# A change to a kernel

A Trainium2 kernel in raw Bass. Each change is traced through the code before it is run; then its result is given, and at the end why.

## The inputs

The reference program's inputs, by name, type and shape:

~~~text
x: float32 [128, 128, 128]
adj: float32 [128, 128]
L0_gnn_Wg0: float32 [128, 128]
L0_gnn_bg0: float32 [128]
L0_gnn_Wg1: float32 [128, 128]
L0_gnn_bg1: float32 [128]
L0_gnn_Wih: float32 [4, 512, 128]
L0_gnn_Whh: float32 [4, 512, 128]
L0_gnn_bih: float32 [4, 512]
L0_gnn_bhh: float32 [4, 512]
L1_gnn_W1: float32 [128, 128]
L1_gnn_b1: float32 [128]
L1_gnn_W2: float32 [128, 128]
L1_gnn_b2: float32 [128]
L2_gnn_W1: float32 [256, 128]
L2_gnn_b1: float32 [256]
L2_gnn_g1: float32 [256]
L2_gnn_be1: float32 [256]
L2_gnn_W2: float32 [128, 256]
L2_gnn_b2: float32 [128]
L2_gnn_g2: float32 [128]
L2_gnn_be2: float32 [128]
L3_gnn_W1: float32 [128, 256]
L3_gnn_W2: float32 [256, 512]
L3_gnn_W3: float32 [512, 128]
~~~

## The kernel

This version passes the check below. Parts that the changes do not touch are left out, as marked.

~~~python
from contextlib import ExitStack
import concourse.bass as bass
from concourse import mybir
P = 128
ALU = mybir.AluOpType
ACT = mybir.ActivationFunctionType
F32 = mybir.dt.float32
AX_X = mybir.AxisListType.X
ds = bass.ds
class Tools:
    def __init__(self, nc, ctx, stage):
        self.nc, self.ctx, self.stage = nc, ctx, stage
    def sb(self, name, shape, dt=F32):
        return self.ctx.enter_context(self.nc.sbuf_tensor(f"{self.stage}_{name}", shape, dt))
    def psum(self, name, shape):
        return self.ctx.enter_context(self.nc.psum_tensor(f"{self.stage}_{name}", shape, F32))
    def sem(self, name):
        return self.ctx.enter_context(self.nc.semaphore(f"{self.stage}_{name}"))
def constants(nc, keep):
    t = Tools(nc, keep, "constant")
    c = {
        "ident": t.sb("ident", [P, P]),
# ... lines 23 to 27 left out
def graph_stage(nc, c, keep, load):
    t = Tools(nc, keep, "graph")
    g = {n: t.sb(n, [P, P]) for n in ("adj", "adjT", "lap", "a_hatT", "weightT")}
    g["row_sum_bias"] = t.sb("row_sum_bias", [P, P])
    with ExitStack() as ctx:
# ... lines 33 to 36 left out
        ps = t.psum("ps_rows", [P, 2, 512])
# ... lines 38 to 44 left out
        chain = t.sem("graph_chain")
# ... lines 46 to 53 left out
        def _(pool):
            nc.gpsimd.memset(c["ident"][:], 0.0).then_inc(ones_set, 1)
# ... lines 56 to 59 left out
            nc.gpsimd.affine_select(out=c["ident"][:], in_=c["ident"][:], compare_op=ALU.not_equal, fill=1.0,
# ... lines 61 to 73 left out
        def _(dve):
            n_links = [0]
            def link(ins):
                n_links[0] += 1
                ins.then_inc(chain, 1)
                dve.wait_ge(chain, n_links[0])
            dve.wait_ge(loaded, 48)
            dve.wait_ge(ident_set, 1)
            link(nc.vector.tensor_reduce(small[:, 0:1], g["adj"][:], AX_X, ALU.add))
            link(nc.vector.tensor_reduce(small[:, 1:2], g["adjT"][:], AX_X, ALU.add))
            link(nc.vector.tensor_tensor(sums[:], g["adj"][:], c["ident"][:], ALU.mult))
            link(nc.vector.tensor_reduce(small[:, 2:3], sums[:], AX_X, ALU.add))
            link(nc.vector.tensor_tensor(small[:, 3:4], small[:, 0:1], small[:, 1:2], ALU.add))
            link(nc.vector.tensor_tensor(small[:, 4:5], small[:, 3:4], small[:, 2:3], ALU.subtract))
            link(nc.vector.tensor_scalar(small[:, 5:6], small[:, 4:5], 0.0, None, ALU.is_gt))
            link(nc.vector.tensor_scalar(small[:, 6:7], small[:, 4:5], 1e-37, None, ALU.max))
            nc.vector.tensor_scalar(small[:, 7:8], small[:, 4:5], 1.0, None, ALU.add).then_inc(degrees, 1)
            link(nc.vector.tensor_tensor(sums[:], g["adj"][:], g["adjT"][:], ALU.add))
            link(nc.vector.tensor_scalar(sums[:], sums[:], -0.5, None, ALU.mult))
            link(nc.vector.scalar_tensor_tensor(g["lap"][:], c["ident"][:], small[:, 4:5], sums[:], ALU.mult, ALU.add))
            link(nc.vector.tensor_tensor(g["a_hatT"][:], g["adjT"][:], c["ident"][:], ALU.add))
            link(nc.vector.tensor_tensor(g["weightT"][:], g["adjT"][:], g["adjT"][:], ALU.mult))
            dve.wait_ge(pooled, 1)
            link(nc.vector.tensor_tensor(small[:, 10:11], small[:, 8:9], small[:, 5:6], ALU.mult))
            link(nc.vector.tensor_scalar(diag_scale[:, 0, :], c["ident"][:], small[:, 10:11], None, ALU.mult))
            nc.vector.tensor_scalar(diag_scale[:, 1, :], c["ident"][:], small[:, 9:10], None, ALU.mult).then_inc(diag_ready, 1)
            dve.wait_ge(rows_ready, 1)
            link(nc.vector.scalar_tensor_tensor(g["lap"][:], g["lap"][:], small[:, 10:11], ps[:, 0, 0:P], ALU.mult, ALU.mult))
            link(nc.vector.scalar_tensor_tensor(g["a_hatT"][:], g["a_hatT"][:], small[:, 9:10], ps[:, 0, P:2 * P], ALU.mult, ALU.mult))
            dve.wait_ge(rows_ready, 2)
            link(nc.vector.tensor_scalar(g["row_sum_bias"][:], ps[:, 1, 0:P], b0[:, 0:1], None, ALU.mult))
    return g
def eigen_stage(nc, c, lap, basis, basisT):
    GRID = 64
    ROUNDS = 3
    CHUNK = 16
    with ExitStack() as keep:
        t = Tools(nc, keep, "eigen")
        qT = t.sb("qT", [P, P])
# ... lines 113 to 216 stand in the diff
        t = Tools(nc, ctx, "tridiagonal")
        work = t.sb("work", [P, P])
        work2 = t.sb("work2", [P, P])
        dB = t.sb("diagonal_rows", [P, P])
        eB = t.sb("off_diagonal_rows", [P, P + 1])
        e2n = t.sb("minus_off_squared", [P, P])
        dS = t.sb("diagonal_scaled", [P, P])
        above = t.sb("super_diagonal", [P, P])
        grid = t.sb("grid", [P, GRID])
        lamg = t.sb("grid_values", [P, GRID])
        term = t.sb("next_term", [P, GRID])
        term2 = t.sb("magnitudes", [P, GRID])
        twist = t.sb("twist", [P, P])
        cut = t.sb("cuts", [P, 2, P // 16 - 1])
        weights = t.sb("merge_weights", [P, P // 16 - 1])
        poly = t.sb("polynomials", [P, CHUNK + 2, GRID])
        sign = t.sb("signs", [P, CHUNK + 1, GRID])
        agree = t.sb("agreements", [P, CHUNK, GRID])
        count = t.sb("count", [P, 2, GRID])
        s = t.sb("bracket_scalars", [P, 32])
        dd = t.sb("both_diagonals", [P, P, 2])
        ee = t.sb("both_off_squared", [P, P, 2])
        X = t.sb("shifted_diagonals", [P, P, 2])
        D = t.sb("pivots", [P, P, 2])
        R = t.sb("pivot_reciprocals", [P, P, 2])
        pair = t.sb("pair", [P, 2])
        Zt = t.sb("vectorsT", [P, P])
        Z = t.sb("vectors", [P, P])
        pr = t.psum("ps_tri", [P, 4, P])
        pz = t.psum("ps_z", [P, 512])[:, 0:P]
        pu = t.psum("ps_basis", [P, 4, P])
        set_up = t.sem("bracket_constants_set")
        bands_ready = t.sem("bands_ready")
        rows_ready = t.sem("band_rows_ready")
        chunk_ready = t.sem("polynomials_ready")
        signs_ready = t.sem("signs_ready")
        norm2_ready = t.sem("vector_norm2_ready")
# ... lines 254 to 261 left out
        chain = t.sem("tridiagonal_chain")
# ... lines 263 to 266 left out
        def _(pool):
            nc.gpsimd.memset(above[:], 0.0).then_inc(set_up, 1)
            nc.gpsimd.iota(IDX2, pattern=[[0, 1]], base=-P, channel_multiplier=2,
                           allow_small_or_imprecise_dtypes=True).then_inc(set_up, 1)
            nc.gpsimd.iota(grid[:], pattern=[[1, GRID]], base=1, channel_multiplier=0,
                           allow_small_or_imprecise_dtypes=True).then_inc(set_up, 1)
            for n, w in enumerate((1.0, 8.0, 1.0, 64.0, 1.0, 8.0, 1.0)):
                nc.gpsimd.memset(weights[:, n:n + 1], w).then_inc(set_up, 1)
            pool.wait_ge(set_up, 10)
            nc.gpsimd.affine_select(out=above[:], in_=above[:], compare_op=ALU.not_equal, fill=1.0,
                                    base=1, pattern=[[-1, P]], channel_multiplier=1).then_inc(set_up, 1)
            nc.gpsimd.memset(agree[:], 0.0).then_inc(agreed, 1)
            pool.wait_ge(agreed, 1)
            with pool.Fori(0, ROUNDS * CHUNKS) as q:
# ... lines 281 to 284 left out
            pool.wait_ge(norm2_ready, 1)
            nc.gpsimd.tensor_tensor(RN, NN, c["neg_half"][:, 0:1], ALU.pow).then_inc(root_ready, 1)
        @block.tensor
        def _(pe):
# ... lines 289 to 292 left out
            nc.tensor.transpose(pz, Zt[:], c["ident"][:]).then_inc(z_ready, 1)
            pe.wait_ge(z_copied, 1)
            nc.tensor.matmul(pu[:, 0, :], qT[:], Z[:], start=True, stop=True)
            nc.tensor.matmul(pu[:, 1, :], Z[:], qT[:], start=True, stop=True).then_inc(u_ready, 1)
        @block.scalar
        def _(act):
            with act.Fori(0, ROUNDS * CHUNKS) as q:
                act.wait_ge(agreed, q + 1)
                act.wait_ge(chunk_ready, q + 1)
                nc.scalar.activation(sign[:], poly[:, 1:CHUNK + 2, :], ACT.Sign).then_inc(signs_ready, 1)
        @block.vector
        def _(dve):
            n_links = [0]
            def link(ins):
                n_links[0] += 1
                ins.then_inc(chain, 1)
                dve.wait_ge(chain, n_links[0])
            V = nc.vector
            dve.wait_ge(set_up, 11)
            link(V.tensor_tensor(work[:], lap[:], c["ident"][:], ALU.mult))
            V.tensor_tensor(work2[:], lap[:], above[:], ALU.mult).then_inc(bands_ready, 1)
# ... lines 314 to 320 left out
            link(V.tensor_tensor(work2[:], dB[:], work[:], ALU.subtract))
# ... lines 322 to 324 left out
            link(V.tensor_tensor(W, HI, LO, ALU.subtract))
            link(V.tensor_scalar(W, W, 1e-30, None, ALU.max))
            link(V.reciprocal(SC, W))
            link(V.tensor_scalar(SC, SC, 8.0, None, ALU.mult))
            link(V.tensor_scalar(dS[:], dB[:], LO, SC, ALU.subtract, ALU.mult))
# ... lines 330 to 338 left out
            with dve.Fori(0, ROUNDS) as r:
                n = [0]
                def link_round(ins):
                    n[0] += 1
                    ins.then_inc(chain, 1)
                    dve.wait_ge(chain, r * LINKS_ROUND + base + n[0])
# ... lines 345 to 348 left out
                for q in range(CHUNKS):
                    for i in range(CHUNK):
                        at = q * CHUNK + i
                        link_round(V.scalar_tensor_tensor(term[:], lamg[:], dS[:, at:at + 1], poly[:, i + 1, :],
                                                          ALU.subtract, ALU.mult))
                        ins = V.scalar_tensor_tensor(poly[:, i + 2, :], poly[:, i, :], e2n[:, at:at + 1], term[:],
                                                     ALU.mult, ALU.add)
                        if i < CHUNK - 1:
                            link_round(ins)
                        else:
                            ins.then_inc(chunk_ready, 1)
# ... lines 360 to 367 left out
                    link_round(V.reciprocal(term[:], term[:]))
# ... lines 369 to 380 left out
                assert n[0] == LINKS_ROUND
            n_links[0] = base + ROUNDS * LINKS_ROUND
            link(V.tensor_scalar(CNT, STEP, 0.5 * (GRID + 1), LAM, ALU.mult, ALU.add))
            link(V.reciprocal(W, SC))
# ... lines 385 to 392 left out
            with dve.Fori(0, 2) as w:
                n = [0]
                def link_pass(ins):
                    n[0] += 1
                    ins.then_inc(chain, 1)
                    dve.wait_ge(chain, w * LINKS_PASS + base2 + n[0])
                link_pass(V.tensor_scalar(X[:], dd[:], LAM, 1e-30, ALU.subtract, ALU.add))
                link_pass(V.tensor_copy(D[:, 0, :], X[:, 0, :]))
                link_pass(V.reciprocal(R[:, 0, :], D[:, 0, :]))
                for i in range(P - 1):
                    link_pass(V.tensor_tensor(pair[:], ee[:, i + 1, :], R[:, i, :], ALU.mult))
                    link_pass(V.tensor_tensor(D[:, i + 1, :], X[:, i + 1, :], pair[:], ALU.subtract))
                    link_pass(V.reciprocal(R[:, i + 1, :], D[:, i + 1, :]))
                link_pass(V.tensor_tensor(work[:], D[:, :, 0], D[:, ::-1, 1], ALU.add))
                link_pass(V.tensor_tensor(work[:], work[:], X[:, :, 0], ALU.subtract))
# ... lines 408 to 419 left out
                link_pass(V.tensor_tensor(Zt[:], Zt[:], twist[:], ALU.subtract))
                link_pass(V.tensor_tensor(work[:], Zt[:], Zt[:], ALU.mult))
                link_pass(V.tensor_reduce(NN, work[:], AX_X, ALU.add))
                V.reciprocal(COR, NN).then_inc(corrected, 1)
# ... lines 424 to 427 left out
                assert n[0] == LINKS_PASS, (n[0], LINKS_PASS)
            n_links[0] = base2 + 2 * LINKS_PASS
            V.tensor_scalar(DMAX, dB[:, 0:1], 1.0, None, ALU.mult).then_inc(norm2_ready, 1)
# ... lines 431 to 434 left out
            link(V.tensor_scalar(cut[:, 0, :], ec, 0.0, 2.0, ALU.is_ge, ALU.mult))
            link(V.scalar_tensor_tensor(cut[:, 0, :], cut[:, 0, :], 1.0, Zt[:, 16:P:16], ALU.subtract, ALU.mult))
# ... lines 437 to 444 left out
            link(V.scalar_tensor_tensor(cut[:, 0, :], cut[:, 0, :], 1.0, cut[:, 1, :], ALU.subtract, ALU.mult))
            link(V.tensor_tensor(cut[:, 0, :], cut[:, 0, :], weights[:], ALU.mult))
            link(V.tensor_reduce(SGN, cut[:, 0, :], AX_X, ALU.add))
            link(V.tensor_scalar(CNT, Zt[:, 0:1], 0.0, 0.5, ALU.is_ge, ALU.mult))
            link(V.tensor_tensor(SGN, SGN, CNT, ALU.add))
            link(V.tensor_scalar(SGN, SGN, 0.25, None, ALU.subtract))
            link(V.tensor_scalar(SGN, SGN, 0.0, 2.0, ALU.is_ge, ALU.mult))
            link(V.tensor_scalar(SGN, SGN, 1.0, None, ALU.subtract))
# ... lines 453 to 458 left out
class Steps:
    def __init__(self, sem, names):
        self.sem, self.names = sem, list(names)
        self.n, self.emitted = len(self.names), 0
        assert len(set(self.names)) == self.n
    def done(self, ins, name):
        assert self.names[self.emitted] == name, (self.names[self.emitted], name)
        self.emitted += 1
        ins.then_inc(self.sem, 1)
# ... lines 468 to 486 left out
        steps, step = readers[tiles.names[k - BANKS]]
# ... lines 488 to 490 left out
        steps, step = readers[tiles.names[last]]
        pe.wait_ge(steps.sem, steps.after_last(i, step))
NORM_DVE = ("sum", "mean", "centre", "square_sum", "variance", "normed")
def norm_vector(nc, dve, i, x, out, squares, stat, combined, activated, rooted, tag=""):
    V = nc.vector
    def own(s, name):
        dve.wait_ge(combined[s].sem, combined[s].after(i, name + tag))
    for s in S:
        combined[s].done(V.tensor_reduce(stat[s][:, 0, :], x[s], AX_X, ALU.add), "sum" + tag)
    for s in S:
        own(s, "sum")
        combined[s].done(V.tensor_scalar(stat[s][:, 0, :], stat[s][:, 0, :], 1.0 / P, None, ALU.mult), "mean" + tag)
    for s in S:
        own(s, "mean")
        combined[s].done(V.tensor_tensor(out[s][:], x[s], stat[s][:, 0, :].unsqueeze(2).to_broadcast([P, GROUP, P]),
                                         ALU.subtract), "centre" + tag)
# ... lines 507 to 509 left out
    for s in S:
        own(s, "square_sum")
        combined[s].done(V.tensor_scalar(stat[s][:, 1, :], stat[s][:, 1, :], 1.0 / P, EPS, ALU.mult, ALU.add),
                         "variance" + tag)
    for s in S:
        dve.wait_ge(rooted[s].sem, rooted[s].after(i, "root" + tag))
        combined[s].done(V.scalar_tensor_tensor(out[s][:], out[s][:], 0.0,
                                                stat[s][:, 2, :].unsqueeze(2).to_broadcast([P, GROUP, P]),
# ... lines 518 to 527 left out
def group_of(X, i, s):
    return X[:, ds(i * (GROUP * len(S)) + s * GROUP, GROUP), :]
def half_of(X, i, s, h):
    return X[:, ds(i * (GROUP * len(S)) + s * GROUP + h * HALF, HALF), :]
def as_graphs(tile):
    return tile.rearrange("p (b n) -> p b n", n=P)
def layer0_stage(nc, c, X, g, load):
    with ExitStack() as ctx:
# ... lines 536 to 538 left out
        bias, bias_hh = t.sb("gate_bias", [P, 16]), t.sb("gate_bias_hh", [P, 16])
# ... lines 540 to 551 left out
        bank = [[t.psum(f"bank{s}{n}", [P, 512]) for n in range(BANKS)] for s in S]
# ... lines 553 to 562 left out
        tiles += [("back", h) for h in range(2)]
        acts = ["square"] + [(k, h) for k in ("copy", "relu0", "relu1") for h in range(2)]
        dves = list(NORM_DVE) + [(k, h) for k in ("bias0", "bias1") for h in range(2)]
        for step in lstm:
# ... lines 567 to 577 left out
        for s in S:
            r = {name: (activated[s], name) for name in tiles if name[0] == "gate"}
            for h in range(2):
# ... lines 581 to 584 left out
                r["back", h] = combined[s], ("add", h)
# ... lines 586 to 591 left out
        def _(sp):
            for dst, src in ((w_ih[:], load["w_ihT"]), (w_hh[:], load["w_hhT"]), (bias[:], load["b_ih"]),
# ... lines 594 to 597 left out
        def _(pool):
            with pool.Fori(0, ITERATIONS) as i:
                norm_pool(nc, pool, i, c, stat, combined, rooted)
        @block.tensor
        def _(pe):
            MM = nc.tensor.matmul
            pe.wait_ge(loaded, 7 * 16)
            with pe.Fori(0, ITERATIONS) as i:
                for s in S:
                    pe.wait_ge(combined[s].sem, combined[s].after(i, "normed"))
                    for h in range(2):
                        wait_for_bank(pe, i, tile_ready[s], ("agg0", h), reader[s])
                        for b in range(HALF):
                            mm = MM(tile(s, ("agg0", h))[:, b * P:(b + 1) * P], H[s][:, h * HALF + b, :],
                                    g["adjT"][:], start=True, stop=True)
                        tile_ready[s].done(mm, ("agg0", h))
                for s in S:
                    for h in range(2):
                        wait_for_bank(pe, i, tile_ready[s], ("lin0", h), reader[s])
                        pe.wait_ge(activated[s].sem, activated[s].after(i, ("copy", h)))
                        tile_ready[s].done(MM(tile(s, ("lin0", h))[:], wg0[:], G[s][:, h * HALF:(h + 1) * HALF, :],
                                              start=True, stop=True), ("lin0", h))
                for s in S:
                    for h in range(2):
                        wait_for_bank(pe, i, tile_ready[s], ("lin1", h), reader[s])
                        pe.wait_ge(activated[s].sem, activated[s].after(i, ("relu0", h)))
                        for b in range(HALF):
                            mm = MM(tile(s, ("lin1", h))[:, b * P:(b + 1) * P], M[s][:, h * HALF + b, :], wg1[:],
                                    start=True, stop=True)
                        tile_ready[s].done(mm, ("lin1", h))
                for s in S:
                    for h in range(2):
                        wait_for_bank(pe, i, tile_ready[s], ("agg1", h), reader[s])
                        pe.wait_ge(combined[s].sem, combined[s].after(i, ("bias1", h)))
                        for b in range(HALF):
                            mm = MM(tile(s, ("agg1", h))[:, b * P:(b + 1) * P], G[s][:, h * HALF + b, :],
                                    g["adjT"][:], start=True, stop=True)
                        tile_ready[s].done(mm, ("agg1", h))
                for n, step in enumerate(lstm):
                    p, j, h = step
                    for s in S:
# ... lines 639 to 644 left out
                        for q in gates_of(j):
# ... lines 646 to 648 left out
                            mm = MM(out, w_ih[:, p - 1, q * P:(q + 1) * P], x, start=True, stop=(j == 0))
                            if j:
                                mm = MM(out, w_hh[:, p - 1, q * P:(q + 1) * P], state[s][:, 0:columns_of(p)],
                                        start=False, stop=True)
                            tile_ready[s].done(mm, name)
                for s in S:
                    pe.wait_ge(combined[s].sem, combined[s].after(i, ("state", *lstm[-1])))
                    for h in range(2):
                        wait_for_bank(pe, i, tile_ready[s], ("back", h), reader[s])
                        for b in range(HALF):
                            mm = nc.tensor.transpose(tile(s, ("back", h))[:, b * P:(b + 1) * P],
                                                     F[s][:, h * HALF + b, :], c["ident"][:])
                        tile_ready[s].done(mm, ("back", h))
        @block.scalar
        def _(act):
# ... lines 664 to 667 left out
            with act.Fori(0, ITERATIONS) as i:
                norm_scalar(nc, act, i, H, G, combined, activated)
                for s in S:
                    for h in range(2):
                        wait_tile(i, s, ("agg0", h))
                        activated[s].done(A(G[s][:, h * HALF:(h + 1) * HALF, :], as_graphs(tile(s, ("agg0", h))[:]),
                                            ACT.Copy), ("copy", h))
# ... lines 675 to 684 left out
                for step in lstm:
                    p, j, h = step
                    n = columns_of(p)
                    for s in S:
                        for q in gates_of(j):
# ... lines 690 to 694 left out
                            activated[s].done(A(gate[s][:, q, 0:n], tile(s, ("gate", *step, q))[:, 0:n],
                                                ACT.Tanh if q == 2 else ACT.Sigmoid, bias=bias[:, k:k + 1]),
# ... lines 697 to 701 left out
        def _(dve):
# ... lines 703 to 708 left out
            V.tensor_tensor(bias[:], bias[:], bias_hh[:], ALU.add).then_inc(prepared, 1)
            with dve.Fori(0, ITERATIONS) as i:
                norm_vector(nc, dve, i, [group_of(X, i, s) for s in S], H, G, stat, combined, activated, rooted)
                for s in S:
                    for h in range(2):
                        wait_tile(i, s, ("lin0", h))
                        combined[s].done(V.tensor_tensor(
                            M[s][:, h * HALF:(h + 1) * HALF, :], as_graphs(tile(s, ("lin0", h))[:]),
                            g["row_sum_bias"][:].unsqueeze(1).to_broadcast([P, HALF, P]), ALU.add), ("bias0", h))
                for s in S:
                    for h in range(2):
                        wait_tile(i, s, ("lin1", h))
                        combined[s].done(V.tensor_tensor(
                            G[s][:, h * HALF:(h + 1) * HALF, :], as_graphs(tile(s, ("lin1", h))[:]),
                            bg1[:].unsqueeze(1).to_broadcast([P, HALF, P]), ALU.add), ("bias1", h))
# ... lines 724 to 752 left out
                for s in S:
                    for h in range(2):
                        wait_tile(i, s, ("back", h))
                        x = half_of(X, i, s, h)
                        combined[s].done(V.tensor_tensor(x, x, as_graphs(tile(s, ("back", h))[:]), ALU.add), ("add", h))
# ... lines 758 to 760 left out
def layer1_stage(nc, c, X, Y, stats, g, basis, basisT, load):
    with ExitStack() as ctx:
# ... lines 763 to 770 left out
        bank = [[t.psum(f"bank{s}{n}", [P, 512]) for n in range(BANKS)] for s in S]
# ... lines 772 to 776 left out
        dves = list(NORM_DVE) + [(k, h) for k in ("bias", "add") for h in range(2)]
# ... lines 778 to 782 left out
        for s in S:
            r = {}
            for h in range(2):
                r["to_basis", h] = activated[s], ("copy", h)
                r["lin1", h] = activated[s], ("relu", h)
                r["lin2", h] = combined[s], ("bias", h)
# ... lines 789 to 804 left out
        def _(pool):
            with pool.Fori(0, ITERATIONS) as i:
# ... lines 807 to 809 left out
        def _(pe):
            MM = nc.tensor.matmul
            pe.wait_ge(loaded, 5 * 16)
            with pe.Fori(0, ITERATIONS) as i:
# ... lines 814 to 816 left out
                for s in S:
                    pe.wait_ge(combined[s].sem, combined[s].after(i, "normed"))
                    for h in range(2):
                        out = start(s, ("to_basis", h))
                        for b in range(HALF):
                            mm = MM(out[:, b * P:(b + 1) * P], H[s][:, h * HALF + b, :], basis[:], start=True, stop=True)
                        tile_ready[s].done(mm, ("to_basis", h))
                for s in S:
                    for h in range(2):
                        out = start(s, ("lin1", h))
                        pe.wait_ge(activated[s].sem, activated[s].after(i, ("copy", h)))
                        tile_ready[s].done(MM(out[:], w1[:], G[s][:, h * HALF:(h + 1) * HALF, :], start=True, stop=True),
                                           ("lin1", h))
                for s in S:
                    for h in range(2):
                        out = start(s, ("lin2", h))
                        pe.wait_ge(activated[s].sem, activated[s].after(i, ("relu", h)))
                        for b in range(HALF):
                            mm = MM(out[:, b * P:(b + 1) * P], M[s][:, h * HALF + b, :], w2[:], start=True, stop=True)
                        tile_ready[s].done(mm, ("lin2", h))
                for s in S:
                    for h in range(2):
                        out = start(s, ("from_basis", h))
                        pe.wait_ge(combined[s].sem, combined[s].after(i, ("bias", h)))
                        tile_ready[s].done(MM(out[:], basisT[:], G[s][:, h * HALF:(h + 1) * HALF, :],
                                              start=True, stop=True), ("from_basis", h))
                for s in S:
                    pe.wait_ge(combined[s].sem, combined[s].after(i, "normed_next"))
                    for h in range(2):
                        out = start(s, ("agg", h))
                        for b in range(HALF):
                            mm = MM(out[:, b * P:(b + 1) * P], H[s][:, h * HALF + b, :], g["a_hatT"][:],
                                    start=True, stop=True)
                        tile_ready[s].done(mm, ("agg", h))
                for s in S:
                    for h in range(2):
                        pe.wait_ge(activated[s].sem, activated[s].after(i, ("keep", h)))
                        for f in range(2):
                            out = start(s, ("batch", h, f))
                            tile_ready[s].done(MM(out[:], w1_next[:, f * P:(f + 1) * P], half_of(Y, i, s, h),
                                                  start=True, stop=True), ("batch", h, f))
        @block.scalar
        def _(act):
# ... lines 860 to 863 left out
            with act.Fori(0, ITERATIONS) as i:
                norm_scalar(nc, act, i, H, G, combined, activated)
                for s in S:
                    for h in range(2):
                        wait_tile(i, s, ("to_basis", h))
                        activated[s].done(A(G[s][:, h * HALF:(h + 1) * HALF, :], as_graphs(tile(s, ("to_basis", h))[:]),
                                            ACT.Copy), ("copy", h))
                for s in S:
                    for h in range(2):
                        wait_tile(i, s, ("lin1", h))
                        activated[s].done(A(M[s][:, h * HALF:(h + 1) * HALF, :], as_graphs(tile(s, ("lin1", h))[:]),
                                            ACT.Relu, bias=b1[:, 0:1]), ("relu", h))
                norm_scalar(nc, act, i, H, G, combined, activated, "_next")
                for s in S:
                    for h in range(2):
                        wait_tile(i, s, ("agg", h))
                        activated[s].done(A(half_of(Y, i, s, h), as_graphs(tile(s, ("agg", h))[:]), ACT.Copy),
                                          ("keep", h))
        @block.vector
        def _(dve):
# ... lines 884 to 887 left out
            with dve.Fori(0, ITERATIONS) as i:
                groups = [group_of(X, i, s) for s in S]
                norm_vector(nc, dve, i, groups, H, G, stat, combined, activated, rooted)
                for s in S:
                    for h in range(2):
                        wait_tile(i, s, ("lin2", h))
                        combined[s].done(V.tensor_tensor(
                            G[s][:, h * HALF:(h + 1) * HALF, :], as_graphs(tile(s, ("lin2", h))[:]),
                            b2[:].unsqueeze(1).to_broadcast([P, HALF, P]), ALU.add), ("bias", h))
# ... lines 897 to 903 left out
                    dve.wait_ge(combined[s].sem, combined[s].after(i, ("add", 1)))
                    V.memset(stat[s][:, 2, :], 0.0)
                norm_vector(nc, dve, i, groups, H, G, stat, combined, activated, rooted, "_next")
                for s in S:
                    for h in range(2):
                        for f in range(2):
                            wait_tile(i, s, ("batch", h, f))
                            combined[s].done(V.bn_stats(stats[:, f, ds(i * 4 + s * 2 + h, 1), :],
                                                        tile(s, ("batch", h, f))[:]), ("stats", h, f))
def layer2_stage(nc, c, Y, stats, stats_out, load):
    with ExitStack() as ctx:
# ... lines 915 to 919 left out
        mean, root, scale, offset = (t.sb(n, [P, 2]) for n in ("mean", "root", "scale", "offset"))
        R = [t.sb(f"hidden{s}", [P, 2, GROUP, P]) for s in S]
        bank = [[t.psum(f"bank{s}{n}", [P, 512]) for n in range(BANKS)] for s in S]
        credit = t.sb("credit", [P, 8])
        tiles = [("lin1", h, f) for h in range(2) for f in range(2)] + [("lin2", h) for h in range(2)]
        acts = [("relu", h, f) for h in range(2) for f in range(2)] + [("bias", h) for h in range(2)]
        dves = [("stats", h) for h in range(2)]
        tile_ready, activated, combined, _ = stream_sems(t, tiles, acts, dves, ["none"])
        loaded, chain = t.sem("weights_loaded"), t.sem("chain")
        variance_ready, root_ready, scaled = t.sem("variance_ready"), t.sem("root_ready"), t.sem("scale_ready")
        reader = []
        for s in S:
            r = {("lin1", h, f): (activated[s], ("relu", h, f)) for h in range(2) for f in range(2)}
            r |= {("lin2", h): (activated[s], ("bias", h)) for h in range(2)}
# ... lines 934 to 949 left out
        def _(pe):
            MM = nc.tensor.matmul
            pe.wait_ge(loaded, 6 * 16)
            with pe.Fori(0, ITERATIONS) as i:
                for s in S:
                    for h in range(2):
                        for f in range(2):
                            wait_for_bank(pe, i, tile_ready[s], ("lin1", h, f), reader[s])
                            tile_ready[s].done(MM(tile(s, ("lin1", h, f))[:], w1[:, f * P:(f + 1) * P],
                                                  half_of(Y, i, s, h), start=True, stop=True), ("lin1", h, f))
                for s in S:
                    for h in range(2):
                        wait_for_bank(pe, i, tile_ready[s], ("lin2", h), reader[s])
                        for f in range(2):
                            pe.wait_ge(activated[s].sem, activated[s].after(i, ("relu", h, f)))
                            mm = MM(tile(s, ("lin2", h))[:], w2[:, f, :], R[s][:, f, h * HALF:(h + 1) * HALF, :],
# ... lines 966 to 968 left out
        def _(act):
            A = nc.scalar.activation
            act.wait_ge(scaled, 1)
            with act.Fori(0, ITERATIONS) as i:
                for s in S:
                    for h in range(2):
                        for f in range(2):
                            act.wait_ge(tile_ready[s].sem, tile_ready[s].after(i, ("lin1", h, f)))
                            activated[s].done(A(R[s][:, f, h * HALF:(h + 1) * HALF, :],
                                                as_graphs(tile(s, ("lin1", h, f))[:]), ACT.Relu,
                                                bias=offset[:, f:f + 1], scale=scale[:, f:f + 1]), ("relu", h, f))
                for s in S:
                    for h in range(2):
                        act.wait_ge(tile_ready[s].sem, tile_ready[s].after(i, ("lin2", h)))
                        activated[s].done(A(half_of(Y, i, s, h), as_graphs(tile(s, ("lin2", h))[:]), ACT.Identity,
                                            bias=b2[:, 0:1]), ("bias", h))
        @block.vector
        def _(dve):
            V = nc.vector
            n_links = [0]
            def link(ins):
                n_links[0] += 1
                ins.then_inc(chain, 1)
                dve.wait_ge(chain, n_links[0])
# ... lines 993 to 998 left out
            link(V.tensor_tensor(scale[:], root[:], g1[:], ALU.mult))
            link(V.tensor_tensor(mean[:], b1[:], mean[:], ALU.subtract))
            link(V.tensor_tensor(mean[:], mean[:], scale[:], ALU.mult))
            V.tensor_tensor(offset[:], mean[:], be1[:], ALU.add).then_inc(scaled, 1)
            with dve.Fori(0, ITERATIONS) as i:
                for s in S:
                    for h in range(2):
                        dve.wait_ge(activated[s].sem, activated[s].after(i, ("bias", h)))
                        combined[s].done(V.bn_stats(stats_out[:, ds(i * 4 + s * 2 + h, 1), :],
                                                    half_of(Y, i, s, h).rearrange("p b n -> p (b n)")), ("stats", h))
def layer3_stage(nc, c, X, Y, stats_out, g, load, out):
    with ExitStack() as ctx:
# ... lines 1011 to 1013 left out
        mv, root, scale, offset = (t.sb(n, [P, k]) for n, k in (("mean_variance", 2), ("root", 1), ("scale", 1),
# ... lines 1015 to 1022 left out
        bank = [[t.psum(f"bank{s}{n}", [P, 512]) for n in range(BANKS)] for s in S]
        credit = t.sb("credit", [P, 8])
        tiles = [("back", h) for h in range(2)] + [("agg1", h) for h in range(2)]
# ... lines 1026 to 1034 left out
        loaded, chain = t.sem("weights_loaded"), t.sem("chain")
# ... lines 1036 to 1038 left out
        for s in S:
            r = {}
            for h in range(2):
                r["back", h] = combined[s], ("residual", h)
# ... lines 1043 to 1056 left out
        def _(sp):
# ... lines 1058 to 1062 left out
            with sp.Fori(0, ITERATIONS) as i:
                for h in range(2):
                    for s in S:
                        sp.wait_ge(combined[s].sem, combined[s].after(i, ("add", h)))
# ... lines 1067 to 1069 left out
        def _(pool):
            pool.wait_ge(variance_ready, 1)
            nc.gpsimd.tensor_tensor(root[:], root[:], c["neg_half"][:, 0:1], ALU.pow).then_inc(root_ready, 1)
            with pool.Fori(0, ITERATIONS) as i:
                norm_pool(nc, pool, i, c, stat, combined, rooted)
        @block.tensor
        def _(pe):
            MM = nc.tensor.matmul
            pe.wait_ge(loaded, 5 * 16)
            with pe.Fori(0, ITERATIONS) as i:
# ... lines 1080 to 1082 left out
                for s in S:
                    for h in range(2):
                        to = start(s, ("back", h))
                        pe.wait_ge(activated[s].sem, activated[s].after(i, ("bn", h)))
                        for b in range(HALF):
                            mm = nc.tensor.transpose(to[:, b * P:(b + 1) * P], G[s][:, h * HALF + b, :], c["ident"][:])
                        tile_ready[s].done(mm, ("back", h))
                for s in S:
                    pe.wait_ge(combined[s].sem, combined[s].after(i, "normed"))
                    for h in range(2):
                        to = start(s, ("agg1", h))
                        for b in range(HALF):
                            mm = MM(to[:, b * P:(b + 1) * P], H[s][:, h * HALF + b, :], g["weightT"][:],
                                    start=True, stop=True)
                        tile_ready[s].done(mm, ("agg1", h))
                for h in range(2):
                    for s in S:
                        pe.wait_ge(activated[s].sem, activated[s].after(i, ("copy1", h)))
                        for n in range(2):
                            to = start(s, ("lin1", h, n))
                            for b in range(2):
                                mm = MM(to[:, b * 2 * P:(b + 1) * 2 * P], G[s][:, h * HALF + n * 2 + b, :], w1[:],
                                        start=True, stop=True)
                            tile_ready[s].done(mm, ("lin1", h, n))
                    for s in S:
                        pe.wait_ge(activated[s].sem, activated[s].after(i, ("relu1", h, 1)))
                        for f in range(2):
                            to = start(s, ("agg2", h, f))
                            for b in range(HALF):
                                mm = MM(to[:, b * P:(b + 1) * P], N1[s][:, b, f * P:(f + 1) * P], g["weightT"][:],
                                        start=True, stop=True)
                            tile_ready[s].done(mm, ("agg2", h, f))
                    for s in S:
                        pe.wait_ge(activated[s].sem, activated[s].after(i, ("copy2", h, 1)))
                        for m in range(4):
                            to = start(s, ("lin2", h, m))
                            for k in range(2):
                                mm = MM(to[:], w2[:, k, m * P:(m + 1) * P], T2[s][:, k, :, :],
                                        start=(k == 0), stop=(k == 1))
                            tile_ready[s].done(mm, ("lin2", h, m))
                    for s in S:
                        pe.wait_ge(activated[s].sem, activated[s].after(i, ("relu2", h, 3)))
                        to = start(s, ("lin3", h))
                        for b in range(HALF):
                            for m in range(4):
                                mm = MM(to[:, b * P:(b + 1) * P], R[s][:, m, b, :], w3[:, m, :],
                                        start=(m == 0), stop=(m == 3))
                        tile_ready[s].done(mm, ("lin3", h))
                    for s in S:
                        to = start(s, ("agg3", h))
                        pe.wait_ge(combined[s].sem, combined[s].after(i, ("copy3", h)))
                        tile_ready[s].done(MM(to[:], g["weightT"][:], V3[s][:], start=True, stop=True), ("agg3", h))
        @block.scalar
        def _(act):
# ... lines 1137 to 1140 left out
            with act.Fori(0, ITERATIONS) as i:
                for s in S:
                    for h in range(2):
                        if h == 0:
                            act.wait_ge(tile_ready[s].sem, tile_ready[s].after_last(i, ("agg3", 1)))
                        activated[s].done(A(G[s][:, h * HALF:(h + 1) * HALF, :], half_of(Y, i, s, h), ACT.Identity,
                                            bias=offset[:, 0:1], scale=scale[:, 0:1]), ("bn", h))
                for s in S:
                    act.wait_ge(tile_ready[s].sem, tile_ready[s].after(i, ("back", 1)))
                norm_scalar(nc, act, i, H, G, combined, activated)
                for s in S:
                    for h in range(2):
                        wait_tile(i, s, ("agg1", h))
                        activated[s].done(A(G[s][:, h * HALF:(h + 1) * HALF, :], as_graphs(tile(s, ("agg1", h))[:]),
                                            ACT.Copy), ("copy1", h))
                for h in range(2):
# ... lines 1157 to 1162 left out
                    for s in S:
                        for f in range(2):
                            wait_tile(i, s, ("agg2", h, f))
                            activated[s].done(A(T2[s][:, f, :, :], as_graphs(tile(s, ("agg2", h, f))[:]), ACT.Copy),
# ... lines 1167 to 1173 left out
        def _(dve):
            V = nc.vector
            n_links = [0]
            def link(ins):
                n_links[0] += 1
                ins.then_inc(chain, 1)
                dve.wait_ge(chain, n_links[0])
# ... lines 1181 to 1186 left out
            link(V.tensor_tensor(scale[:], root[:], g2[:], ALU.mult))
            link(V.tensor_tensor(mv[:, 0:1], mv[:, 0:1], scale[:], ALU.mult))
            V.tensor_tensor(offset[:], be2[:], mv[:, 0:1], ALU.subtract).then_inc(scaled, 1)
            with dve.Fori(0, ITERATIONS) as i:
                for s in S:
                    for h in range(2):
                        wait_tile(i, s, ("back", h))
                        x = half_of(X, i, s, h)
                        combined[s].done(V.tensor_tensor(x, x, as_graphs(tile(s, ("back", h))[:]), ALU.add),
# ... lines 1196 to 1208 left out
def program(nc, load, out):
    with ExitStack() as keep:
# ... lines 1211 to 1220 left out
        eigen_stage(nc, c, g["lap"], basis, basisT)
# ... lines 1222 to 1261 left out
~~~

## The check

Each version is built for the chip and then run in the instruction-level simulator with its race detector on. The run must end, and the outputs must be finite and agree with the reference within bounds. A version can fail by a data race, a semaphore race, a deadlock, NaN or inf, wrong values, a read of memory that it has not written, or a refusal by the build. The simulator fills memory that was never written with NaN and refuses most reads of bytes that still belong to an earlier tile.

## Change 1, to the kernel above

~~~diff
--- before.py
+++ after.py
@@ -113,104 +113,124 @@
         with ExitStack() as ctx:
             t = Tools(nc, ctx, "reduction")
             below = t.sb("below", [P, P])
+            unit = t.sb("unit", [P, 2 * P])
             vb = t.sb("reflector_rows", [P, P])
             ub = t.sb("update_rows", [P, P])
             junk = t.sb("junk", [P, P])
-            s = t.sb("reflector_scalars", [P, 12])
-            SG, NR, RR, NEG_R, C2 = (s[:, i:i + 1] for i in range(5))
-            xm, se, v, vs, us = (s[:, i:i + 1] for i in range(5, 10))
-            ps_norm = t.psum("ps_norm", [P, 512])
-            ps_vv = t.psum("ps_vv", [P, 512])[:, 0:1]
-            ps_v = t.psum("ps_v", [P, 512])[:, 0:P]
-            ps_av = t.psum("ps_av", [P, 512])
+            tiny = t.sb("tiny", [P, 1])
+            s = t.sb("reflector_scalars", [P, 16])
+            SG, NR, RR, NEG_R, C2, TT, AL2, VV = (s[:, i:i + 1] for i in range(8))
+            se, v, vs, us = (s[:, i:i + 1] for i in range(8, 12))
+            spread = t.sb("spread", [P, 2 + P])
+            xm = spread[:, 0:1]
+            ps_x = t.psum("ps_x", [P, 512])
+            n2, al, x_rows = ps_x[:, 0:1], ps_x[:, 1:2], ps_x[:, 2:2 + P]
+            av_rows = t.psum("ps_av_rows", [P, 512])[:, 0:P]
+            av = t.psum("ps_av", [P, 512])[:, 0:1]
             ps_q = t.psum("ps_q", [P, 512])[:, 0:P]
-            n2, al = ps_norm[:, 0:1], ps_norm[:, 1:2]
-            av_rows, av = ps_av[:, 0:P], ps_av[:, P:P + 1]
             set_up = t.sem("constants_set")
             column_ready = t.sem("column_ready")
-            norm2_ready = t.sem("norm2_ready")
+            tiny_set = t.sem("tiny_set")
+            pick_ready = t.sem("pick_ready")
+            spread_ready = t.sem("spread_ready")
+            sign_ready = t.sem("sign_ready")
             norm_ready = t.sem("norm_ready")
             reflector_ready = t.sem("reflector_ready")
-            vv_ready = t.sem("vv_ready")
-            v_rows_ready = t.sem("v_rows_ready")
-            v_rows_copied = t.sem("v_rows_copied")
             product_ready = t.sem("product_ready")
+            column_product_ready = t.sem("column_product_ready")
             q_product_ready = t.sem("q_product_ready")
             chain = t.sem("chain")
             block = ctx.enter_context(nc.Block())
-            STEPS = P - 1
+            STEPS = P - 2
+            UNROLL = 3
             @block.gpsimd
             def _(pool):
                 nc.gpsimd.memset(below[:], 1.0).then_inc(set_up, 1)
-                pool.wait_ge(set_up, 1)
+                nc.gpsimd.memset(unit[:, 0:P], 0.0).then_inc(set_up, 1)
+                nc.gpsimd.memset(unit[:, P:P + 1], 1.0).then_inc(set_up, 1)
+                nc.gpsimd.memset(unit[:, P + 1:], 0.0).then_inc(set_up, 1)
+                nc.gpsimd.tensor_copy(spread[:, 2:], c["ident"][:]).then_inc(set_up, 1)
+                pool.wait_ge(set_up, 5)
                 nc.gpsimd.affine_select(out=below[:], in_=below[:], compare_op=ALU.is_gt, fill=0.0,
                                         base=0, pattern=[[-1, P]], channel_multiplier=1).then_inc(set_up, 1)
+                nc.gpsimd.tensor_copy(spread[:, 1:2], c["ident"][:, 1:2]).then_inc(pick_ready, 1)
+                with pool.Fori(0, STEPS - 1) as k:
+                    pool.wait_ge(spread_ready, k + 1)
+                    nc.gpsimd.tensor_copy(spread[:, 1:2], c["ident"][:, ds(k + 2, 1)]).then_inc(pick_ready, 1)
             @block.tensor
             def _(pe):
                 MM = nc.tensor.matmul
+                pe.wait_ge(set_up, 6)
                 with pe.Fori(0, STEPS) as k:
                     pe.wait_ge(column_ready, k + 1)
-                    MM(al, xm.to_broadcast([P, P]), c["ident"][:, ds(k + 1, 1)], start=True, stop=True)
-                    MM(n2, xm.to_broadcast([P, P]), xm, start=True, stop=True).then_inc(norm2_ready, 1)
+                    pe.wait_ge(pick_ready, k + 1)
+                    MM(ps_x[:, 0:2 + P], xm.to_broadcast([P, P]), spread[:], start=True, stop=True).then_inc(spread_ready, 1)
                     pe.wait_ge(reflector_ready, k + 1)
-                    MM(ps_vv, v.to_broadcast([P, P]), v, start=True, stop=True).then_inc(vv_ready, 1)
-                    MM(ps_v, v.to_broadcast([P, P]), c["ident"][:], start=True, stop=True).then_inc(v_rows_ready, 1)
-                    MM(av, lap[:], v, start=True, stop=True)
                     MM(av_rows, v.to_broadcast([P, P]), lap[:], start=True, stop=True).then_inc(product_ready, 1)
+                    MM(av, lap[:], v, start=True, stop=True).then_inc(column_product_ready, 1)
                     MM(ps_q, v.to_broadcast([P, P]), qT[:], start=True, stop=True).then_inc(q_product_ready, 1)
             @block.scalar
             def _(act):
+                act.wait_ge(tiny_set, 1)
                 for k in range(STEPS):
-                    act.wait_ge(norm2_ready, k + 1)
+                    act.wait_ge(spread_ready, k + 1)
+                    nc.scalar.activation(SG, al, ACT.Sign, bias=tiny[:, 0:1]).then_inc(sign_ready, 1)
                     nc.scalar.activation(NR, n2, ACT.Sqrt).then_inc(norm_ready, 1)
-                    act.wait_ge(v_rows_ready, k + 1)
-                    nc.scalar.activation(vb[:], ps_v, ACT.Copy).then_inc(v_rows_copied, 1)
             @block.vector
             def _(dve):
                 V = nc.vector
-                dve.wait_ge(set_up, 2)
+                V.memset(tiny[:], 1e-30).then_inc(tiny_set, 1)
                 V.tensor_copy(qT[:], c["ident"][:]).then_inc(chain, 1)
+                dve.wait_ge(set_up, 6)
                 dve.wait_ge(chain, 1)
-                LINKS = 13
-                with dve.Fori(0, STEPS) as k:
-                    n = [1]
-                    def step(ins):
-                        n[0] += 1
-                        ins.then_inc(chain, 1)
-                    def own():
-                        dve.wait_ge(chain, k * LINKS + n[0])
-                    V.tensor_tensor(xm, lap[:, ds(k, 1)], below[:, ds(k, 1)], ALU.mult).then_inc(column_ready, 1)
-                    dve.wait_ge(norm2_ready, k + 1)
-                    dve.wait_ge(norm_ready, k + 1)
-                    step(V.tensor_scalar(SG, al, 0.0, 2.0, ALU.is_ge, ALU.mult))
-                    own()
-                    step(V.tensor_scalar(se, SG, 1.0, c["ident"][:, ds(k + 1, 1)], ALU.subtract, ALU.mult))
-                    own()
-                    V.scalar_tensor_tensor(v, se, NR, xm, ALU.mult, ALU.add).then_inc(reflector_ready, 1)
-                    dve.wait_ge(vv_ready, k + 1)
-                    step(V.tensor_scalar(RR, ps_vv, 1e-30, None, ALU.max))
-                    own()
-                    step(V.reciprocal(RR, RR))
-                    own()
-                    step(V.tensor_scalar(NEG_R, RR, -1.0, None, ALU.mult))
-                    step(V.tensor_scalar(vs, v, -2.0, RR, ALU.mult, ALU.mult))
-                    own()
-                    dve.wait_ge(product_ready, k + 1)
-                    dve.wait_ge(v_rows_copied, k + 1)
-                    step(V.tensor_tensor_reduce(out=junk[:], in0=av_rows, in1=vb[:], scale=NEG_R, scalar=0.0,
-                                                op0=ALU.mult, op1=ALU.add, accum_out=C2))
-                    own()
-                    step(V.scalar_tensor_tensor(ub[:], vb[:], C2, av_rows, ALU.mult, ALU.add))
-                    step(V.scalar_tensor_tensor(us, v, C2, av, ALU.mult, ALU.add))
-                    own()
-                    step(V.scalar_tensor_tensor(lap[:], ub[:], vs, lap[:], ALU.mult, ALU.add))
-                    step(V.tensor_scalar(us, us, -2.0, RR, ALU.mult, ALU.mult))
-                    dve.wait_ge(q_product_ready, k + 1)
-                    step(V.scalar_tensor_tensor(qT[:], ps_q, vs, qT[:], ALU.mult, ALU.add))
-                    own()
-                    step(V.scalar_tensor_tensor(lap[:], vb[:], us, lap[:], ALU.mult, ALU.add))
-                    own()
-                    assert n[0] == LINKS + 1, n[0]
+                LINKS = 16
+                with dve.Fori(0, STEPS // UNROLL) as k3:
+                    for m in range(UNROLL):
+                        k = k3 * UNROLL + m
+                        n = [1]
+                        def step(ins):
+                            n[0] += 1
+                            ins.then_inc(chain, 1)
+                        def own(back=0):
+                            dve.wait_ge(chain, k3 * (UNROLL * LINKS) + (m * LINKS + n[0] - back))
+                        V.tensor_tensor(xm, lap[:, ds(k, 1)], below[:, ds(k, 1)], ALU.mult).then_inc(column_ready, 1)
+                        dve.wait_ge(sign_ready, k + 1)
+                        step(V.tensor_scalar(se, c["ident"][:, ds(k + 1, 1)], SG, None, ALU.mult))
+                        own()
+                        dve.wait_ge(norm_ready, k + 1)
+                        V.scalar_tensor_tensor(v, se, NR, xm, ALU.mult, ALU.add).then_inc(reflector_ready, 1)
+                        step(V.tensor_scalar(AL2, al, SG, 2.0, ALU.mult, ALU.mult))
+                        step(V.tensor_scalar(TT, SG, NR, None, ALU.mult))
+                        own(back=1)
+                        step(V.tensor_scalar(VV, AL2, NR, NR, ALU.add, ALU.mult))
+                        own(back=1)
+                        step(V.scalar_tensor_tensor(vb[:], unit[:, ds(k * -1 + (P - 1), P)], TT, x_rows,
+                                                    ALU.mult, ALU.add))
+                        own(back=1)
+                        step(V.scalar_tensor_tensor(VV, VV, 1e-30, n2, ALU.add, ALU.add))
+                        own()
+                        step(V.reciprocal(RR, VV))
+                        own()
+                        step(V.tensor_scalar(NEG_R, RR, -1.0, None, ALU.mult))
+                        dve.wait_ge(reflector_ready, k + 1)
+                        step(V.tensor_scalar(vs, v, -2.0, RR, ALU.mult, ALU.mult))
+                        own()
+                        dve.wait_ge(product_ready, k + 1)
+                        step(V.tensor_tensor_reduce(out=junk[:], in0=av_rows, in1=vb[:], scale=NEG_R, scalar=0.0,
+                                                    op0=ALU.mult, op1=ALU.add, accum_out=C2))
+                        own()
+                        step(V.scalar_tensor_tensor(ub[:], vb[:], C2, av_rows, ALU.mult, ALU.add))
+                        dve.wait_ge(column_product_ready, k + 1)
+                        step(V.scalar_tensor_tensor(us, v, C2, av, ALU.mult, ALU.add))
+                        own()
+                        step(V.scalar_tensor_tensor(lap[:], ub[:], vs, lap[:], ALU.mult, ALU.add))
+                        step(V.tensor_scalar(us, us, -2.0, RR, ALU.mult, ALU.mult))
+                        dve.wait_ge(q_product_ready, k + 1)
+                        step(V.scalar_tensor_tensor(qT[:], ps_q, vs, qT[:], ALU.mult, ALU.add))
+                        own(back=1)
+                        step(V.scalar_tensor_tensor(lap[:], vb[:], us, lap[:], ALU.mult, ALU.add))
+                        own()
+                        assert n[0] == LINKS + 1, n[0]
         tridiagonal_vectors(nc, c, lap, qT, basis, basisT, GRID, ROUNDS, CHUNK)
 def tridiagonal_vectors(nc, c, lap, qT, basis, basisT, GRID, ROUNDS, CHUNK):
     with ExitStack() as ctx:
~~~

### Trace

1. The diff, in order.
- Allocations: adds `unit` [P, 256], `tiny` [P, 1] and `spread` [P, 130]; `s` grows to 16 columns, of which 12 are named; `xm` moves to `spread[:, 0:1]`.
- PSUM: `ps_norm`, `ps_vv`, `ps_v` and the shared `ps_av` give way to `ps_x` (n2, al, x_rows) and separate `av_rows` and `av` banks; `ps_q` stays. Five banks become four.
- Semaphores: adds `tiny_set`, `pick_ready`, `spread_ready`, `sign_ready`, `column_product_ready`; drops the norm2, vv and v_rows ones.
- `STEPS` goes from 127 to 126, with `UNROLL` 3.
- Pool: fills `unit`, copies ident into `spread`, feeds column 1 once per trip.
- PE: one 130-column matmul replaces four small ones.
- ACT: Sign with a bias, then Sqrt; the copy to `vb` is gone.
- DVE: 16 links per step, `own(back=1)`, |v|² computed algebraically.

2. Initial contents. Pool increments `set_up` in five instructions, waits for 5, and `affine_select` makes 6. PE and DVE both wait for 6, which needs all of them. The fills `unit[:, 0:P]`, `[P:P+1]` and `[P+1:]` cover 0..255 without overlap. `spread[:, 2:]` is written before PE reads it. Column 0 comes from DVE (`column_ready`), column 1 from Pool (`pick_ready`). `tiny` is written by DVE, and ACT waits for `tiny_set` 1. No byte is read unwritten.

3. Does Pool overwrite column 1 too early or hold the wrong column? The first copy is ident column 1, giving pick 1. Trip k waits `spread_ready` k+1, raised when matmul k completes, then copies column k+2. PE trip 0 uses pick 1 and column 1; trip 60 uses pick 61 and column 61; trip 125 uses pick 126 and column 126. Pool has 125 trips (k 0..124), its last column is 126 and its last wait is `spread_ready` 125 of 126. The counts agree and no cycle exists: matmul k needs only the pick that follows matmul k-1. DVE writes column 0 and Pool column 1, which are different bytes.

4. The matmul gives out[i, j] = sum_p xm[p]·spread[p, j]: column 0 is the squared norm, column 1 is x[k+1], columns 2..129 are x along the row on every partition. The output is 130 fp32, 520 bytes of a 2 KiB bank. `start=True, stop=True` makes it a group by itself.

5. PSUM banks. ACT reads `ps_x` in Sign and Sqrt. DVE's first read, `AL2` from `al`, follows `dve.wait_ge(norm_ready, k + 1)`. Could Sign still be reading then? DVE has also waited for `sign_ready` k+1, so both ACT reads have ended. The `se` instruction between the two waits touches only SBUF. PE then writes `av_rows`, `av` and `ps_q`, each a 512-fp32 bank of its own. While DVE reads `av_rows` after `product_ready`, PE may be writing `av`; that is now a different bank. `av` is read after `column_product_ready`, `ps_q` after `q_product_ready`. The next write of `ps_x` waits for `column_ready` k+2, issued behind DVE's last full `own()`. No bank meets two engines.

6. Chain counts. Steps are se, AL2, TT, VV, vb, VV, RR, NEG_R, vs, reduce, ub, us, lap, us, qT, lap: 16, so n ends at 17 = `LINKS + 1`. The wait base is k3·48 + m·16, and the qT copy supplies the initial 1. First trip, m=0: se gives 2 and the wait is 2. Then m=1: se brings the chain to 18 and the wait is 16+2. At k3=20, m=1, se waits for 960+16+2=978 after 61·16+1=977 earlier increments. The last wait is 41·48+32+17=2017 = 126·16+1. And 126/3 = 42 leaves no remainder.

7. The partial waits, relative to the step:
- After AL2 (3) and TT (4), the wait is 3; `VV` reads AL2.
- After VV (5), the wait is 4; `vb` reads TT.
- After vb (6), the wait is 5; the second VV reads the first.
- After lap (14), us (15) and qT (16), the wait is 15; the last `lap` reads both lap and us.

Could the newer increment meet the wait instead of the older one? All chain increments come from DVE instructions. The Trainium skill calls the VectorE queue strict FIFO and says a next op does not start until the pipe empties, except that a next op that is not held starts earlier. It warns that this does not make the data of the older write visible without a semaphore; here each read does wait on its producer's own count, and the younger instruction cannot finish first. The suspicion closes on that order.

8. Vectors outside the chain. `v` increments only `reflector_ready`. `vs` reads v behind `dve.wait_ge(reflector_ready, k + 1)`; AL2, TT, VV and vb do not touch v. The next `xm` write comes after that wait, so v's read of xm has ended, and PE's and Pool's use of `spread` does not conflict. The `se` and NR reads by v end there too. ACT rewrites SG and NR for the next step only after the next `spread_ready`, behind DVE's full wait for 17, which covers AL2, TT, VV.

9. `lap` and `qT`. PE reads `lap` in the av_rows and av matmuls; DVE's first write of lap comes after both `product_ready` and `column_product_ready`. qT is written after `q_product_ready`, which also ends PE's reads of v. The final `own()` at 17 includes qT at 16. Closed.

10. Dynamic offsets. `unit[:, ds(k * -1 + (P - 1), P)]` starts at 127 for k=0, 67 for k=60 and 2 for k=125; the ends are 255, 195 and 130, inside 256. The single 1 sits at column 128, so position j = k+1, as wanted. `ds(k + 1, 1)` peaks at 126. The negative multiplier is a new form of expression; no printed line shows how the builder lowers it.

11. Operands. `vb` takes SBUF `unit`, an SBUF scalar and PSUM `x_rows`; VV takes SBUF VV and PSUM n2; at most one tensor input of each comes from PSUM. Scalars are fp32, all starts are in quadrant 0. Pool touches only SBUF. ACT Sign reads PSUM with a [P, 1] bias.

12. Arithmetic. v = x + s·r·e with r = NR, so |v|² = n2 + 2·s·α·r + r². The code gives (2·α·s + r)·r + n2 + 1e-30, which holds for whatever r the Sqrt returned, and s·α is not negative, so no cancellation occurs. The row form has the same s·r at k+1. For α = 0 the bias makes Sign(1e-30) = 1, as the old `is_ge` did. For a zero column, VV is 1e-30, RR is 1e30, v is 0 and every update is 0·finite: no NaN. The added 1e-30 matters only where |v|² is near 1e-23 or below, far under the rounding left by an fp32 reduction.

13. The dropped step k=126. The column below the diagonal has one entry, so the old reflector only flipped row and column 127. The matrix is already tridiagonal after k=125. The flip changes the sign of the last off-diagonal, of component 127 of each vector and of row 127 of qT, and these cancel in the basis. Does the vector sign choice see it? Printed lines use `Zt[:, 16:P:16]` (16..112), `Zt[:, 0:1]` and seven cuts; none is component 127. Lines 437 to 444 are left out, and `cut` has only seven columns there. The squared off-diagonals do not see the sign. Forecast: unchanged basis.

14. Weighing. No fault follows from the printed lines. The riskiest new access is the last `lap` update after `own(back=1)`, closed by the wait for count 15 with DVE in order. The remaining doubt is the builder's treatment of `k * -1` and the left-out sign lines. The forecast is a pass.

Verdict before the run: it passes the check (chance of passing: 87 in 100).

### Result

The version passed the check.

## Why change 1 passed

A near version failed with a semaphore race:

~~~text
SemaphoreRace: Pool (I-159) waits for semaphore $109 reduction_constants_set >= 1, which can be met by Pool (I-153) (incremented it to 1) and also by Pool (I-153) (incremented it to 1), Pool (I-154) (incremented it to 2), Pool (I-155) (incremented it to 4), Pool (I-156) (incremented it to 5), Pool (I-157) (incremented it to 6): on hardware the wait may pass after either.
~~~

From that version to this one:

~~~diff
--- before.py
+++ after.py
@@ -131,4 +131,5 @@
             set_up = t.sem("constants_set")
             column_ready = t.sem("column_ready")
+            tiny_set = t.sem("tiny_set")
             pick_ready = t.sem("pick_ready")
             spread_ready = t.sem("spread_ready")
@@ -150,5 +151,5 @@
                 nc.gpsimd.memset(unit[:, P + 1:], 0.0).then_inc(set_up, 1)
                 nc.gpsimd.tensor_copy(spread[:, 2:], c["ident"][:]).then_inc(set_up, 1)
-                pool.wait_ge(set_up, 1)
+                pool.wait_ge(set_up, 5)
                 nc.gpsimd.affine_select(out=below[:], in_=below[:], compare_op=ALU.is_gt, fill=0.0,
                                         base=0, pattern=[[-1, P]], channel_multiplier=1).then_inc(set_up, 1)
@@ -171,5 +172,5 @@
             @block.scalar
             def _(act):
-                act.wait_ge(set_up, 6)
+                act.wait_ge(tiny_set, 1)
                 for k in range(STEPS):
                     act.wait_ge(spread_ready, k + 1)
@@ -179,7 +180,7 @@
             def _(dve):
                 V = nc.vector
-                V.memset(tiny[:], 1e-30).then_inc(set_up, 1)
+                V.memset(tiny[:], 1e-30).then_inc(tiny_set, 1)
                 V.tensor_copy(qT[:], c["ident"][:]).then_inc(chain, 1)
-                dve.wait_ge(set_up, 7)
+                dve.wait_ge(set_up, 6)
                 dve.wait_ge(chain, 1)
                 LINKS = 16
~~~

The fragile place is the set-up count. In the passing version `set_up` receives increments from Pool alone. Five come before `pool.wait_ge(set_up, 5)`, so the wait has one meaning: `below`, all three parts of `unit` and the `spread` copy are done. `affine_select` then makes 6, which PE and DVE await.

The near version waited `pool.wait_ge(set_up, 1)` behind the same five Pool instructions, while DVE's `V.memset(tiny[:], 1e-30)` also incremented `set_up`. The message says I-159's wait for 1 can be met by I-153 alone or by I-153 to I-157 together. The listed values skip 3, which is likely the DVE memset. Both sets contain I-153. By the code's counts, DVE's increment alone could also meet it before the `below` memset ends.

The deciding rule is behind the message: where every increment is 1, as on `set_up`, an increment that a wait does not count must be ordered after the wait or after the increments that it counts, and DVE's was ordered after neither. By the code's counts, raising the wait to 5 alone would have left four Pool increments plus DVE's able to meet it (not run). Moving `tiny` to `tiny_set` closes that. In the older kernel one memset preceded the wait for 1, and nothing else printed incremented `set_up` before it.

The DVE chain's `own(back=1)` waits also passed with a younger increment in flight, all from one engine. So the mixed engines, not the several Pool increments, triggered the report.

On a chip. No chip run of this version is shown, and a pass in the simulator leaves that open.

The trace in hindsight. The forecast was right. Step 2 decided it for the printed fault, counting five Pool increments, a wait for 5 and a sixth from `affine_select`; it did not ask why `tiny` needs its own semaphore. One step is false. Step 12 says "s·α is not negative": with `bias=tiny[:, 0:1]`, α between -1e-30 and 0 gives s = 1, so s·α is negative, by less than 1e-30 in size. The term 2·s·α·r is then below 2e-30·r in size, so it cancels nothing that matters. The pass settles, for the simulator, the doubt over `k * -1` and the partial waits. Step 13 rested on the left-out sign lines; the run's values agreed with the reference.

To carry over. When set-up instructions are added to a shared semaphore, recount every wait on it: each increment that a wait does not count should be ordered after the wait or after the increments that it counts, and an increment from another engine belongs on its own semaphore if the count could be reached without the intended producer.
